# A change to a kernel

A Trainium2 kernel in raw Bass. Each change is traced through the code before it is run; then its result is given, and at the end why.

## The inputs

From the reference program:

~~~python
kernel_name = 'mk_metaformer_d1_conv_nhwc512_r4_15d77f'
_drawn_inputs = setup_inputs
def setup_inputs(seed: int=0):
    np.random.seed(seed)
    _w = jnp.asarray
    def _rec_inputs():
        import jax
        import jax.numpy as jnp
        _gk = jax.random.key(seed)
        x = -0.000125 + 0.9999 * jax.random.normal(jax.random.fold_in(_gk, 1), (16, 16, 16, 128), jnp.float32)
        return x
    x = _rec_inputs()
    def _L0_conv_setup():
        import jax, jax.numpy as jnp
        import numpy as np
        GROUPS = 8
        STRIDES = (1, 1)
        DILATION = (1, 1)
        key = jax.random.key(seed)
        k1, k2, k3 = jax.random.split(key, 3)
        inputs = jax.random.normal(k1, (16, 16, 16, 128), dtype=jnp.float32)
        kernel = jax.random.normal(k2, (3, 3, 128 // GROUPS, 128), dtype=jnp.float32) * 0.05
        bias = jax.random.normal(k3, (128,), dtype=jnp.float32) * 0.05
        return {'inputs': inputs, 'kernel': kernel, 'bias': bias}
    _L0_conv_all = _L0_conv_setup()
    _L0_conv_in = {k: v for k, v in _L0_conv_all.items() if k in ('kernel', 'bias')}
    del _L0_conv_all
    def _L0_ffn_setup():
        import jax, jax.numpy as jnp
        import numpy as np
        B, S, D, H, E, K = (2, 512, 128, 256, 8, 2)
        def _moe(x, router_w, w_gate, w_up, w_down):
            bsz, seq, d = x.shape
            flat = x.reshape(-1, d)
            logits = flat @ router_w.T
            topk_vals, topk_idx = jax.lax.top_k(logits, K)
            topk_w = jax.nn.softmax(topk_vals, axis=-1)
            s = flat.shape[0]
            dense_w = jnp.zeros((s, E), dtype=flat.dtype).at[jnp.arange(s)[:, None], topk_idx].add(topk_w)
            g = jnp.einsum('sd,edh->esh', flat, w_gate)
            u = jnp.einsum('sd,edh->esh', flat, w_up)
            y = jnp.einsum('esh,ehd->esd', jax.nn.silu(g) * u, w_down)
            out = jnp.einsum('esd,se->sd', y, dense_w)
            return out.reshape(bsz, seq, d)
        key = jax.random.key(seed)
        k1, k2, k3, k4, k5 = jax.random.split(key, 5)
        return {'x': jax.random.normal(k1, (B, S, D), dtype=jnp.float32), 'router_w': jax.random.normal(k2, (E, D), dtype=jnp.float32) * D ** (-0.5), 'w_gate': jax.random.normal(k3, (E, D, H), dtype=jnp.float32) * D ** (-0.5), 'w_up': jax.random.normal(k4, (E, D, H), dtype=jnp.float32) * D ** (-0.5), 'w_down': jax.random.normal(k5, (E, H, D), dtype=jnp.float32) * H ** (-0.5)}
    _L0_ffn_all = _L0_ffn_setup()
    _L0_ffn_in = {k: v for k, v in _L0_ffn_all.items() if k in ('router_w', 'w_gate', 'w_up', 'w_down')}
    del _L0_ffn_all
    return {'x': x, 'L0_conv_kernel': _L0_conv_in['kernel'], 'L0_conv_bias': _L0_conv_in['bias'], 'L0_ffn_router_w': _L0_ffn_in['router_w'], 'L0_ffn_w_gate': _L0_ffn_in['w_gate'], 'L0_ffn_w_up': _L0_ffn_in['w_up'], 'L0_ffn_w_down': _L0_ffn_in['w_down']}
def setup_inputs(seed=0):
    import zlib
    import numpy as np
    out = dict(_drawn_inputs(seed))
    spreads = {}
    factors = {}
    for name, (base, spread) in spreads.items():
        noise = np.random.default_rng([zlib.crc32(name.encode()), seed]).standard_normal(out[name].shape)
        drawn = base * np.exp(spread * noise) if base else spread * noise
        out[name] = jnp.asarray(drawn.astype(out[name].dtype))
    for name, factor in factors.items():
        out[name] = (out[name] * factor).astype(out[name].dtype)
    return out
~~~

## The kernel

This version passes the check below. Parts that the changes do not touch are left out, as marked.

~~~python
from contextlib import ExitStack
import numpy as np
import concourse.bass as bass
from concourse import mybir
ALU = mybir.AluOpType
ACT = mybir.ActivationFunctionType
AX = mybir.AxisListType
F32 = mybir.dt.float32
F32R = mybir.dt.float32r
BF16 = mybir.dt.bfloat16
U32 = mybir.dt.uint32
I32 = mybir.dt.int32
P = 128
IMG, HH, WW = 2, 16, 16
PAIRS = HH // 2
N = IMG * HH * WW
TT = N // P
CHUNKS = 8
TOK = CHUNKS * N
E = 8
H = 256
GROUPS = 8
GC = P // GROUPS
CH = 2
HC = P // CH
# ... lines 26 to 39 stand in the diff
TILES = [2 * nt + E - 1 for nt in NT]
SLOTS = [(t + 1) // 2 for t in TILES]
FIRST = [sum(SLOTS[:g]) for g in range(len(SETS))]
# ... lines 43 to 51 stand in the diff
WROW = 2 * 2 * H + 2 * P
RING = 8
# ... lines 54 to 58 left out
def metaformer_moe(nc, x_rows, x_cols, conv_k, conv_b, router, gate_up_w, down_w, out):
    zs = [nc.dram_tensor(f"zs{g}", [E * CAP[g] + P, ROW], F32, kind="Internal").ap() for g in range(len(SETS))]
    yb = nc.dram_tensor("yb", [2 * TOK, P], F32, kind="Internal").ap()
    with ExitStack() as ctx:
        def sb(name, shape, dt=F32):
            return ctx.enter_context(nc.sbuf_tensor(name, shape, dt))
        def sem(name):
            return ctx.enter_context(nc.semaphore(name))
# ... lines 67 to 77 stand in the diff
        own8 = sb("own8", [P, GROUPS, GC])
        own = sb("own", [P, HG, GC])
# ... lines 80 to 82 left out
        spare = sb("spare", [P, max(E * 2 * H, 2 * max(NT) * P)])
        ew = spare[:, 0:E * 2 * H].rearrange("p (e c) -> p e c", e=E)
        yt = spare[:, 0:2 * max(NT) * P].rearrange("p (k t c) -> p k t c", k=2, c=P)
        wall = sb("wall", [P, E * WROW], F32R)
        wall3 = wall[:].rearrange("p (e c) -> p e c", e=E)
        rows = sb("rows", [P, 2, CHUNKS * TT, ROW])
        xt = rows[:, 0, :, 0:P]
        xc = sb("xc", [P, CHUNKS, N])
        xn = [sb(f"xn{b}", [P, CH * IMG, P]) for b in range(2)]
        pad = [sb(f"pad{b}", [P, CH * IMG, PAIRS + 1, WW + 2]) for b in range(2)]
        relu = [sb(f"relu{b}", [P, N]) for b in range(2)]
        bn1, bn2 = sb("bn1", [P, TT, 6]), sb("bn2", [P, TT, 6])
        mv1, mv2 = sb("mv1", [P, CHUNKS * TT, 2]), sb("mv2", [P, CHUNKS * TT, 2])
# ... lines 96 to 109 stand in the diff
        gap, gap_n, th = sb("gap", [P, BT]), sb("gap_n", [P, BT]), sb("th", [P, BT])
        chosen = sb("chosen", [P, 2, BT, E])
        slot_f = sb("slot_f", [P, 2, BT])
        slot = sb("slot", [P, 2, CHUNKS * TT], U32)
# ... lines 114 to 125 left out
        hT = [sb(f"hT{b}", [P, 2, H]) for b in range(2)]
        y = [sb(f"y{b}", [P, 2, P]) for b in range(YB)]
        def bank(name, cols=N):
            return ctx.enter_context(nc.psum_tensor(name, [P, cols], F32))
        ps_z, ps_y0 = bank("ps_z"), bank("ps_y0")
        ps_gu0, ps_gu1 = bank("ps_gu0", 2 * N), bank("ps_gu1", 2 * N)
# ... lines 132 to 138 stand in the diff
            return (ps_h[:], ps_y1[:])[(b - LAST - 1) % 2]
        def logits_of(b):
            cols = (BATCHES[b][1] - BATCHES[b][0]) * TT * E
# ... lines 142 to 150 left out
        x_loaded = [sem(f"x_loaded{n}") for n in range(CHUNKS)]
        xc_loaded = [sem(f"xc_loaded{n}") for n in range(CHUNKS)]
        ck_loaded, bias_loaded, rw_loaded = sem("ck_loaded"), sem("bias_loaded"), sem("rw_loaded")
        ew_loaded = [sem(f"ew_loaded{e}") for e in range(E)]
        down_loaded = sem("down_loaded")
        ident_zeroed, ident_ready, centre_ready = sem("ident_zeroed"), sem("ident_ready"), sem("centre_ready")
        pads_zeroed, neghalf_ready, nulls_ready = sem("pads_zeroed"), sem("neghalf_ready"), sem("nulls_ready")
        iod_ready, upper_ready, ids_ready = sem("iod_ready"), sem("upper_ready"), sem("ids_ready")
        own_ready, ckw_ready = sem("own_ready"), sem("ckw_ready")
        rstd1_warm = sem("rstd1_warm")
        rwT_ready, rwc_ready = sem("rwT_ready"), sem("rwc_ready")
        w_ready_ps, w_hi_ready, w_lo_ready = sem("w_ready_ps"), sem("w_hi_ready"), sem("w_lo_ready")
        bn1_ready, mv1_ready, ve1_ready, rstd1_made, rstd1_ready = (
            sem("bn1_ready"), sem("mv1_ready"), sem("ve1_ready"), sem("rstd1_made"), sem("rstd1_ready"))
        xn_ready, xnT_ready = sem("xn_ready"), sem("xnT_ready")
        pad_even, pad_odd = sem("pad_even"), sem("pad_odd")
        conv_ready, relu_ready, t_ready = sem("conv_ready"), sem("relu_ready"), sem("t_ready")
# ... lines 168 to 175 stand in the diff
        scattered = [sem(f"scattered{n}") for n in range(CHUNKS)]
        table_step, entry_ready, table_ps_ready, table_ready, regions_ready = (
            sem("table_step"), sem("entry_ready"), sem("table_ps_ready"), sem("table_ready"), sem("regions_ready"))
        nulls_stored = [sem(f"nulls_stored{g}") for g in range(len(SETS))]
        zt_loaded = [sem(f"zt_loaded{r}") for r in range(RING)]
        zT_ready, z_hi_ready, z_lo_ready = sem("zT_ready"), sem("z_hi_ready"), sem("z_lo_ready")
        gu_ready, sg_ready, h_ready, hps_ready, hT_ready = (
            sem("gu_ready"), sem("sg_ready"), sem("h_ready"), sem("hps_ready"), sem("hT_ready"))
        yps_ready, y_ready = sem("yps_ready"), sem("y_ready")
        y_stored = [sem(f"y_stored{b}") for b in range(YB)]
        yt_loaded = [sem(f"yt_loaded{i}") for i in range(CHUNKS * TT // PIECE)]
        first_added, rows_ready, out_stored = sem("first_added"), sem("rows_ready"), sem("out_stored")
# ... lines 188 to 197 left out
        def _(sp):
            def load_x(n):
                sp.dma_start(xt[:, n * TT:(n + 1) * TT, :], x_rows[n]).then_inc(x_loaded[n], 16)
            def load_xc(n):
                sp.dma_start(xc[:, n, :], x_cols[n]).then_inc(xc_loaded[n], 16)
# ... lines 203 to 225 stand in the diff
                sp.dma_start(zs[g][E * CAP[g]:E * CAP[g] + P, :], nulls[:]).then_inc(nulls_stored[g], 16)
            def pad_regions(g):
# ... lines 228 to 237 left out
            def load_units(first, last):
                g = SET_OF_UNIT[first]
                i = 2 * (first - FIRST[g])
                held = sum(COUNT[first:last])
# ... lines 242 to 284 left out
        def _(pe):
            def keep_warm(times):
                for _ in range(times):
                    nc.tensor.matmul(ps_y1[:, 0:P], ident[:], ident[:], start=True, stop=True)
            def transpose_x(n):
                pe.wait_ge(xn_ready, n + 1)
                if n >= 2:
                    pe.wait_ge(pad_even, n - 1)
                    pe.wait_ge(pad_odd, n - 1)
                for q in range(TT):
                    last = nc.tensor.transpose(ps_x[n % 2][:, q * P:(q + 1) * P], xn[n % 2][:, q, :], ident[:])
                last.then_inc(xnT_ready, 1)
            def conv(n, h):
# ... lines 298 to 309 left out
                last.then_inc(conv_ready, 1)
            def transpose_t(n):
# ... lines 312 to 317 stand in the diff
            def logits(n):
                b = BATCH_OF[n]
                if n == BATCHES[b][0] and b >= 2:
                    pe.wait_ge(slots_ready, b - 1)
# ... lines 322 to 324 left out
                for t in range(TT):
                    last = nc.tensor.matmul(logits_of(b)[:, (n - BATCHES[b][0]) * TT + t, :],
                                            xc[:, n, t * P:(t + 1) * P], rwc[:], start=True, stop=True)
# ... lines 328 to 336 stand in the diff
                pe.wait_ge(passed_ready, len(SETS) + b - SET_OF_BATCH[b])
                dst = ranks_of(b)
                nc.tensor.matmul(dst, upper[:], mask[:, BT - held:BT + 1, :], start=True, stop=False)
                nc.tensor.matmul(dst, ones[:], passed[:, b:b + 1, :].broadcast_to([P, held + 1, E]),
# ... lines 341 to 345 left out
                last.then_inc(rank_ready, 1)
            def table(g):
                pe.wait_ge(entry_ready, g + 1)
                for c in range(2):
                    last = nc.tensor.matmul(table_of(g)[0:1, c * TILES[g]:(c + 1) * TILES[g]],
                                            entry[0:TILES[g], c:c + 1], ident[0:TILES[g], 0:TILES[g]],
                                            start=True, stop=True)
                last.then_inc(table_ps_ready, 1)
            def experts_of(first, last):
                g = SET_OF_UNIT[first]
                i = 2 * (first - FIRST[g])
                held = sum(COUNT[first:last])
# ... lines 358 to 382 left out
            def transpose_h(u):
                pe.wait_ge(h_ready, u + 1)
                if u == 0:
                    pe.wait_ge(slots_ready, LAST)
# ... lines 387 to 392 left out
            def down(u, at):
                pe.wait_ge(hT_ready, u + 1)
                if u == 1:
                    pe.wait_ge(table_ready, len(SETS))
                if u >= 2:
                    pe.wait_ge(y_ready, u - 1)
                for s in range(COUNT[u]):
                    for j in range(2):
                        last = nc.tensor.matmul(ps_y[u % 2][:, s * P:(s + 1) * P], hT[u % 2][:, s, j * P:(j + 1) * P],
                                                wall[:, bass.ds(at[s] + 4 * H + j * P, P)].bitcast(F32),
                                                start=j == 0, stop=j == 1)
                last.then_inc(yps_ready, 1)
            pe.wait_ge(ident_ready, 1)
            keep_warm(12)
# ... lines 407 to 434 stand in the diff
            transpose_t(CHUNKS - 1)
            rank(LAST)
            at = {}
            pe.wait_ge(pad_even, CHUNKS)
            pe.wait_ge(pad_odd, CHUNKS)
            pe.wait_ge(relu_ready, CH * CHUNKS)
            pe.wait_ge(t_copied, 2 * CHUNKS)
            pe.wait_ge(w_hi_ready, E)
            pe.wait_ge(w_lo_ready, E)
# ... lines 444 to 459 left out
        def _(act):
            def normalise_x(n):
# ... lines 462 to 472 left out
            def pads(n):
                act.wait_ge(xnT_ready, n + 1)
                if n >= 2:
                    act.wait_ge(conv_ready, CH * (n - 1))
                for rows_of, par in parities[:1 if n < DVE_PADS else 2]:
                    nc.scalar.copy(pad[n % 2][rows_of, :, par:par + PAIRS, 1:1 + WW],
                                   ps_x[n % 2][rows_of, :].rearrange(banded, q=CH * IMG, j=PAIRS)
                                   ).then_inc((pad_even, pad_odd)[par], 1)
            def conv_relu(n, h):
                act.wait_ge(conv_ready, CH * n + h + 1)
                if h == 0 and n >= 2:
                    act.wait_ge(t_ready, n - 1)
                for rows_of, par in parities:
                    last = nc.scalar.activation(
                        relu[n % 2][h * HC:(h + 1) * HC, :].rearrange("p (b k m) -> p b k m", b=IMG, k=2)[:, :, par, :],
                        ps_conv[h][rows_of, 0:N // CH].rearrange("p (b m) -> p b m", b=IMG),
                        ACT.Relu, bias=bias[rows_of, h:h + 1])
                last.then_inc(relu_ready, 1)
            def copy_rows(n):
                act.wait_ge(t_rows_ready, n + 1)
                for k in range(2):
                    nc.scalar.copy(rows[:, k, n * TT:(n + 1) * TT, 0:P], ps_t.rearrange("p (t c) -> p t c", t=TT)
                                   ).then_inc(t_copied, 1)
            def row_scalars(b):
# ... lines 497 to 500 left out
                if b >= 1:
                    act.wait_ge(w_ready, b)
                nc.scalar.activation(th[:], gap_n[:], ACT.Tanh, scale=0.5).then_inc(th_ready, 1)
                act.wait_ge(th_ready, b + 1)
                nc.scalar.activation(rows[:, 0, i, WEIGHT], th[:, 0:c], ACT.Identity, bias=half[:, 0:1],
                                     scale=half[:, 0:1])
                nc.scalar.activation(rows[:, 1, i, WEIGHT], th[:, 0:c], ACT.Identity, bias=half[:, 0:1],
# ... lines 508 to 514 stand in the diff
                if u >= 2:
                    act.wait_ge(gu_ready, u - 1)
                nc.scalar.copy(z_hi[u % 2][:].rearrange("p s c -> p (s c)")[:, 0:c], ps_z[:, 0:c]
# ... lines 518 to 533 left out
                last.then_inc(y_ready, 1)
            act.dma_start(ck[:], conv_k).then_inc(ck_loaded, 16)
# ... lines 536 to 566 stand in the diff
                    z_heads(u + 1)
                if u < UNITS:
# ... lines 569 to 572 left out
        def _(dve):
            def stats_x(n):
                dve.wait_ge(x_loaded[n], 16)
                if n >= 1:
                    dve.wait_ge(mv1_ready, n)
                for t in range(TT):
                    nc.vector.bn_stats(bn1[:, t, :], xt[:, n * TT + t, :]).then_inc(bn1_ready, 1)
                dve.wait_ge(bn1_ready, (n + 1) * TT)
                for t in range(TT):
                    last = nc.vector.bn_aggr(mv1[:, n * TT + t, :], bn1[:, t, :])
                last.then_inc(mv1_ready, 1)
            def variance_x(group):
                i = tiles_of(X_GROUPS[group])
                dve.wait_ge(mv1_ready, X_GROUPS[group][1])
                nc.vector.tensor_scalar(ve1[:, i], mv1[:, i, 1], 1.0, EPS_CONV, ALU.mult, ALU.add
                                        ).then_inc(ve1_ready, 1)
            newtons = [0]
            def inverse_root(v, dst):
# ... lines 591 to 596 left out
                for k in range(3):
# ... lines 598 to 602 left out
                    nc.vector.tensor_tensor(scaled[:, 0:c], square[:, 0:c], v, ALU.mult).then_inc(newton_step, 1)
# ... lines 604 to 608 left out
            def shift_x(group):
                i = tiles_of(X_GROUPS[group])
                if group < POOL_GROUPS:
                    dve.wait_ge(rstd1_made, group + 1)
                else:
                    dve.wait_ge(ve1_ready, group + 1)
                    inverse_root(ve1[:, i], rstd1[:, i])
                nc.vector.scalar_tensor_tensor(nmr1[:, i], mv1[:, i, 0], -1.0, rstd1[:, i], ALU.mult, ALU.mult
                                               ).then_inc(rstd1_ready, 1)
            def pad_odds(n):
                rows_of, par = parities[1]
                dve.wait_ge(xnT_ready, n + 1)
                nc.vector.tensor_copy(pad[n % 2][rows_of, :, par:par + PAIRS, 1:1 + WW],
                                      ps_x[n % 2][rows_of, :].rearrange(banded, q=CH * IMG, j=PAIRS)
                                      ).then_inc(pad_odd, 1)
            def residual(n):
                dve.wait_ge(relu_ready, CH * (n + 1))
                dve.wait_ge(xc_loaded[n], 16)
                nc.vector.tensor_tensor(xc[:, n, :], relu[n % 2][:], xc[:, n, :], ALU.add).then_inc(t_ready, 1)
            def stats_t(n):
                dve.wait_ge(t_copied, 2 * n + 1)
                if n >= 1:
                    dve.wait_ge(mv2_ready, n)
                for t in range(TT):
                    nc.vector.bn_stats(bn2[:, t, :], xt[:, n * TT + t, :]).then_inc(bn2_ready, 1)
                dve.wait_ge(bn2_ready, (n + 1) * TT)
                for t in range(TT):
                    last = nc.vector.bn_aggr(mv2[:, n * TT + t, :], bn2[:, t, :])
                last.then_inc(mv2_ready, 1)
            def deviation_t(b):
                i = tiles_of(BATCHES[b])
                dve.wait_ge(mv2_ready, BATCHES[b][1])
                nc.vector.tensor_scalar(ve2[:, i], mv2[:, i, 1], 1.0, EPS_FFN, ALU.mult, ALU.add
                                        ).then_inc(ve2_ready, 1)
                if b >= POOL_BATCHES:
                    dve.wait_ge(ve2_ready, b + 1)
# ... lines 645 to 685 stand in the diff
                nc.vector.tensor_tensor(mask[:, BT - c:BT, :], oh[:, 0, 0:c], oh[:, 1, 0:c], ALU.add
                                        ).then_inc(mask_ready, 1)
            def scale_gap(b):
                c = (BATCHES[b][1] - BATCHES[b][0]) * TT
                dve.wait_ge(gap_made, b + 1)
                if b < POOL_BATCHES:
                    dve.wait_ge(rstd2_made, b + 1)
                if b >= 1:
                    dve.wait_ge(th_ready, b)
                nc.vector.tensor_tensor(gap_n[:, 0:c], gap[:, 0:c], rstd2[:, tiles_of(BATCHES[b])], ALU.mult
                                        ).then_inc(gap_ready, 1)
            def slots(b):
                i, c = tiles_of(BATCHES[b]), (BATCHES[b][1] - BATCHES[b][0]) * TT
                dve.wait_ge(rank_ready, b + 1)
                nc.vector.tensor_tensor(chosen[:, :, 0:c], oh[:, :, 0:c],
                                        ranks_of(b)[:, 0:c, :].rearrange("p (o t) e -> p o t e", o=1)
                                        .broadcast_to([P, 2, c, E]), ALU.mult).then_inc(slot_step, 1)
                dve.wait_ge(slot_step, 2 * b + 1)
                nc.vector.tensor_reduce(slot_f[:, :, 0:c], chosen[:, :, 0:c], AX.X, ALU.add).then_inc(slot_step, 1)
                dve.wait_ge(slot_step, 2 * b + 2)
                nc.vector.tensor_copy(slot[:, :, i], slot_f[:, :, 0:c]).then_inc(slots_ready, 1)
            def pass_on(b):
                c = (BATCHES[b][1] - BATCHES[b][0]) * TT
                done = sum(not closes(a) for a in range(b))
                if done:
                    dve.wait_ge(passed_ready, len(SETS) + done)
                nc.vector.tensor_reduce(held_sum[:], mask[:, BT - c:BT, :].rearrange("p t e -> p e t"), AX.X, ALU.add
                                        ).then_inc(held_summed, 1)
                dve.wait_ge(held_summed, done + 1)
                nc.vector.tensor_tensor(passed[:, b + 1, :], passed[:, b, :], held_sum[:], ALU.add
                                        ).then_inc(passed_ready, 1)
            TABLE_STEPS = 8
            def table(g):
                s, last_b = g * TABLE_STEPS, SETS[g][1] - 1
                dve.wait_ge(rank_ready, last_b + 1)
                nc.vector.tensor_tensor(count[:], ends_of(g), ecap[:, g, :], ALU.subtract).then_inc(table_step, 1)
# ... lines 722 to 735 left out
                nc.vector.tensor_reduce(ends[:], tri_t[:], AX.X, ALU.add).then_inc(table_step, 1)
# ... lines 737 to 741 left out
                nc.vector.tensor_reduce(entry_s[:], passed_by[:], AX.X, ALU.add).then_inc(table_step, 1)
# ... lines 743 to 746 left out
                nc.vector.tensor_scalar(entry[:, 1:2], entry_s[:, 1:2], tile_row[:], float(E * CAP[g]),
                                        ALU.add, ALU.min).then_inc(entry_ready, 1)
            def table_row(g):
                dve.wait_ge(table_ps_ready, g + 1)
# ... lines 751 to 757 stand in the diff
                dve.wait_ge(z_hi_ready, u + 1)
                if u >= 2:
                    dve.wait_ge(gu_ready, u - 1)
                nc.vector.tensor_tensor(z_lo[u % 2][:].rearrange("p s c -> p (s c)")[:, 0:c], ps_z[:, 0:c],
                                        z_hi[u % 2][:].rearrange("p s c -> p (s c)")[:, 0:c].bitcast(F32), ALU.subtract
                                        ).then_inc(z_lo_ready, 1)
            def gated(u):
# ... lines 765 to 767 left out
                for s in range(COUNT[u]):
                    last = nc.vector.scalar_tensor_tensor(
# ... lines 770 to 779 left out
            def add_rows(g, i):
# ... lines 781 to 783 left out
                nc.vector.tensor_tensor(sums, sums, yt[:, 0, i * PIECE:(i + 1) * PIECE, :], ALU.add
                                        ).then_inc(first_added, 1)
                dve.wait_ge(first_added, piece + 1)
                nc.vector.tensor_tensor(sums, sums, yt[:, 1, i * PIECE:(i + 1) * PIECE, :], ALU.add
# ... lines 788 to 793 stand in the diff
                ckw[:].rearrange("p k (a g o) -> p (k a) g o", a=2, g=HG),
# ... lines 795 to 840 stand in the diff
                if u + 1 < UNITS:
                    z_tails(u + 1)
                if u < UNITS:
# ... lines 844 to 855 left out
        def _(pool):
            last_row = [nc.gpsimd.to_reg(E * CAP[g] - 1) for g in range(len(SETS))]
            last_token = nc.gpsimd.to_reg(2 * TOK - 1)
            def rstd_x(group):
                i = tiles_of(X_GROUPS[group])
                pool.wait_ge(ve1_ready, group + 1)
                nc.gpsimd.tensor_tensor(rstd1[:, i], ve1[:, i], neghalf[:, 0:i.stop - i.start], ALU.pow
                                        ).then_inc(rstd1_made, 1)
            def rstd_t(b):
                i = tiles_of(BATCHES[b])
# ... lines 866 to 879 stand in the diff
                        rows[:, k, n * TT + t, :], None, bounds_check=last_row[g], oob_is_err=False
                    ).then_inc(scattered[n], 16)
            def combine_rows(u):
                pool.wait_ge(y_ready, u + 1)
                for s in range(COUNT[u]):
                    nc.gpsimd.indirect_dma_start(
                        yb, bass.IndirectOffsetOnAxis(zt[:, u % RING, s, ID:ID + 1].bitcast(U32), 0),
                        y[u % YB][:, s, :], None, bounds_check=last_token, oob_is_err=False
                    ).then_inc(y_stored[u % YB], 16)
            nc.gpsimd.memset(ident[:], 0.0).then_inc(ident_zeroed, 1)
            nc.gpsimd.memset(neghalf[:], -0.5).then_inc(neghalf_ready, 1)
# ... lines 891 to 893 left out
            nc.gpsimd.affine_select(out=ident[:], in_=ident[:], compare_op=ALU.not_equal, fill=1.0, base=0,
                                    pattern=[[-1, P]], channel_multiplier=1).then_inc(ident_ready, 1)
            nc.gpsimd.memset(centre[:], -1.0 / P).then_inc(centre_ready, 1)
            pool.wait_ge(neghalf_ready, 3)
            nc.gpsimd.tensor_tensor(rstd1[:, 0:1], half[:, 0:1], neghalf[:, 0:1], ALU.pow).then_inc(rstd1_warm, 1)
            pool.wait_ge(centre_ready, 1)
            nc.gpsimd.affine_select(out=centre[:], in_=centre[:], compare_op=ALU.not_equal, fill=1.0 - 1.0 / P, base=0,
                                    pattern=[[-1, P]], channel_multiplier=1).then_inc(centre_ready, 1)
            nc.gpsimd.memset(own8[:], 1.0).then_inc(own_ready, 1)
            pool.wait_ge(own_ready, 1)
            nc.gpsimd.affine_select(out=own8[:], in_=own8[:], compare_op=ALU.is_ge, fill=0.0, base=0,
                                    pattern=[[-GC, GROUPS], [0, GC]], channel_multiplier=1).then_inc(own_ready, 1)
            pool.wait_ge(own_ready, 2)
            nc.gpsimd.affine_select(out=own8[:], in_=own8[:], compare_op=ALU.is_ge, fill=0.0, base=GC - 1,
                                    pattern=[[GC, GROUPS], [0, GC]], channel_multiplier=-1).then_inc(own_ready, 1)
            pool.wait_ge(own_ready, 3)
            nc.gpsimd.tensor_tensor(own[:], own8[:, 0:HG], own8[:, HG:GROUPS], ALU.add).then_inc(own_ready, 1)
            for b in range(2):
                nc.gpsimd.memset(pad[b][:], 0.0).then_inc(pads_zeroed, 1)
            pool.wait_ge(rstd1_warm, 1)
            rstd_x(0)
            nc.gpsimd.memset(ones[:], 1.0).then_inc(upper_ready, 1)
            nc.gpsimd.memset(upper[:], 1.0).then_inc(upper_ready, 1)
            nc.gpsimd.memset(tri[:], 1.0).then_inc(upper_ready, 1)
            pool.wait_ge(upper_ready, 3)
            nc.gpsimd.affine_select(out=upper[:], in_=upper[:], compare_op=ALU.is_gt, fill=0.0, base=0,
                                    pattern=[[1, P]], channel_multiplier=-1).then_inc(upper_ready, 1)
# ... lines 921 to 927 stand in the diff
                               allow_small_or_imprecise_dtypes=True).then_inc(iod_ready, 1)
                nc.gpsimd.iota(passed[:, SETS[g][0], :], pattern=[[CAP[g] // P, E]], base=0, channel_multiplier=0,
                               allow_small_or_imprecise_dtypes=True).then_inc(passed_ready, 1)
                for k in range(2):
                    nc.gpsimd.iota(rows[:, k, tiles_of(SET_CHUNKS[g]), ID].bitcast(I32), pattern=[[1, NT[g]]],
                                   base=GOFF[g] + k * TOK, channel_multiplier=NT[g]).then_inc(ids_ready, 1)
            nc.gpsimd.iota(tile_id[:], pattern=[[0, 1]], base=0, channel_multiplier=1,
                           allow_small_or_imprecise_dtypes=True).then_inc(iod_ready, 1)
            nc.gpsimd.iota(tile_row[:], pattern=[[0, 1]], base=0, channel_multiplier=P,
                           allow_small_or_imprecise_dtypes=True).then_inc(iod_ready, 1)
            nc.gpsimd.memset(mask[:, BT, :], 0.0).then_inc(iod_ready, 1)
            nc.gpsimd.memset(gap_n[:], 0.0).then_inc(iod_ready, 1)
            nc.gpsimd.memset(nulls[:], 0.0).then_inc(nulls_ready, 1)
            pool.wait_ge(nulls_ready, 1)
            nc.gpsimd.memset(nulls[:, ID:ID + 1].bitcast(U32), NOWHERE).then_inc(nulls_ready, 1)
# ... lines 943 to 958 stand in the diff
    from concourse.bass_utils import run_bass_kernel_spmd
    gate, up, down = (np.asarray(w) for w in (L0_ffn_w_gate, L0_ffn_w_up, L0_ffn_w_down))
    x = np.asarray(x)
    tokens = x.reshape(CHUNKS, IMG, PAIRS, 2, WW, P).transpose(0, 1, 3, 2, 4, 5).reshape(CHUNKS, TT, P, P)
# ... lines 963 to 983 left out
~~~

## The check

Each version is built for the chip and then run in the instruction-level simulator with its race detector on. The run must end, and the outputs must be finite and agree with the reference within bounds. A version can fail by a data race, a semaphore race, a deadlock, NaN or inf, wrong values, a read of memory that it has not written, or a refusal by the build. The simulator fills memory that was never written with NaN and refuses most reads of bytes that still belong to an earlier tile.

## Change 1, to the kernel above

~~~diff
--- before.py
+++ after.py
@@ -26,14 +26,13 @@
 HG = GROUPS // CH
 BANDS = 2 * 3
 EPS_CONV, EPS_FFN = 1e-6, 1e-5
-BATCHES = [(0, 1), (1, 2), (2, 4), (4, 6), (6, 8)]
-SETS = [(0, 3), (3, 5)]
+BATCHES = [(n, n + 1) for n in range(CHUNKS)]
+SETS = [(0, 4), (4, 8)]
 LAST = len(BATCHES) - 1
 SET_OF_BATCH = [g for g, (b0, b1) in enumerate(SETS) for _ in range(b0, b1)]
 BATCH_OF = [b for b, (c0, c1) in enumerate(BATCHES) for _ in range(c0, c1)]
-BATCH_AT = {c1 - 1: b for b, (c0, c1) in enumerate(BATCHES)}
 SET_CHUNKS = [(BATCHES[b0][0], BATCHES[b1 - 1][1]) for b0, b1 in SETS]
-BT = 2 * TT
+BT = max(c1 - c0 for c0, c1 in BATCHES) * TT
 NT = [(c1 - c0) * TT for c0, c1 in SET_CHUNKS]
 GOFF = [c0 * N for c0, c1 in SET_CHUNKS]
 CAP = [nt * P + P for nt in NT]
@@ -43,9 +42,9 @@
 UNITS = sum(SLOTS)
 SET_OF_UNIT = [g for g, s in enumerate(SLOTS) for _ in range(s)]
 COUNT = [min(2, TILES[g] - 2 * (u - FIRST[g])) for u, g in enumerate(SET_OF_UNIT)]
-X_GROUPS = [(0, 1), (1, 2), (2, 4), (4, 6), (6, 8)]
+X_GROUPS = [(0, 1), (1, 2), (2, 4), (4, 8)]
 POOL_GROUPS, POOL_BATCHES = 3, 1
-CENTRE_STEP = 3
+EARLY = 4
 DVE_PADS = 2
 ROW = P + 3
 ID, WEIGHT, RSTD = P, P + 1, P + 2
@@ -67,11 +66,11 @@
         ident = sb("ident", [P, P])
         centre = sb("centre", [P, P])
         ones, upper = sb("ones", [P, P], BF16), sb("upper", [P, P], BF16)
-        iod = sb("iod", [P, BT, E])
+        expert_id = sb("expert_id", [P, E])
         ecap = sb("ecap", [P, len(SETS), E])
         tri = sb("tri", [P, E, E])
         tile_id, tile_row = sb("tile_id", [P, 1]), sb("tile_row", [P, 1])
-        neghalf = sb("neghalf", [P, BT])
+        neghalf = sb("neghalf", [P, 4 * TT])
         half = sb("half", [P, 2])
         nulls = sb("nulls", [P, ROW])
         ck = sb("ck", [P, CH * BANDS * 2, GC])
@@ -96,14 +95,11 @@
         ve1, ve2 = sb("ve1", [P, CHUNKS * TT]), sb("ve2", [P, CHUNKS * TT])
         rstd1, rstd2 = sb("rstd1", [P, CHUNKS * TT]), sb("rstd2", [P, CHUNKS * TT])
         nmr1 = sb("nmr1", [P, CHUNKS * TT])
-        guess = [sb(f"guess{b}", [P, BT]) for b in range(2)]
-        square, scaled = sb("square", [P, BT]), sb("scaled", [P, BT])
-        mx, mx2 = sb("mx", [P, BT]), sb("mx2", [P, BT])
-        is_top, is_top2 = sb("is_top", [P, BT, E]), sb("is_top2", [P, BT, E])
-        score, score2 = sb("score", [P, BT, E]), sb("score2", [P, BT, E])
-        best, best2 = sb("best", [P, BT]), sb("best2", [P, BT])
+        guess = [sb(f"guess{b}", [P, 4 * TT]) for b in range(2)]
+        square, scaled = sb("square", [P, 4 * TT]), sb("scaled", [P, 4 * TT])
+        sorted_l = sb("sorted_l", [P, BT, E])
+        sorted_e = sb("sorted_e", [P, BT, E], U32)
         oh = sb("oh", [P, 2, BT, E])
-        rest = sb("rest", [P, BT, E])
         mask = sb("mask", [P, BT + 1, E], BF16)
         held_sum = sb("held_sum", [P, E])
         passed = sb("passed", [P, len(BATCHES), E], BF16)
@@ -132,7 +128,7 @@
         ps_h, ps_y1 = bank("ps_h"), bank("ps_y1")
         ps_x = [ps_z[:], ps_y0[:]]
         ps_conv = [ps_gu0[:, 0:N], ps_gu0[:, N:2 * N]]
-        ps_t, ps_w = ps_gu1[:, 0:N], ps_gu1[:, N:2 * N]
+        ps_t, ps_w = ps_gu1[:, 0:N], [ps_gu1[:, 0:N]] + [ps_gu1[:, N:2 * N]] * (E - 1)
         ps_gu = [ps_gu0[:], ps_gu1[:]]
         ps_y = [ps_y0[:], ps_y1[:]]
         def ps_route(b):
@@ -168,8 +164,8 @@
         t_rows_ready, t_copied, logits_ready = sem("t_rows_ready"), sem("t_copied"), sem("logits_ready")
         bn2_ready, mv2_ready, ve2_ready, rstd2_made, newton_step = (
             sem("bn2_ready"), sem("mv2_ready"), sem("ve2_ready"), sem("rstd2_made"), sem("newton_step"))
-        top_step, oh2_ready, mask_ready, rank_ready, slot_step, slots_ready = (
-            sem("top_step"), sem("oh2_ready"), sem("mask_ready"), sem("rank_ready"),
+        sorted_ready, chosen_ready, oh_ready, mask_ready, rank_ready, slot_step, slots_ready = (
+            sem("sorted_ready"), sem("chosen_ready"), sem("oh_ready"), sem("mask_ready"), sem("rank_ready"),
             sem("slot_step"), sem("slots_ready"))
         held_summed, passed_ready = sem("held_summed"), sem("passed_ready")
         gap_made, gap_ready, th_ready, w_ready = sem("gap_made"), sem("gap_ready"), sem("th_ready"), sem("w_ready")
@@ -203,23 +199,21 @@
             def load_gate_up(e):
                 sp.dma_start(ew[:, e], gate_up_w[:, e]).then_inc(ew_loaded[e], 16)
             load_x(0)
+            load_gate_up(0)
+            load_gate_up(1)
             load_x(1)
+            load_gate_up(2)
             load_x(2)
             load_xc(0)
+            load_gate_up(3)
             load_x(3)
             load_xc(1)
-            load_x(4)
-            load_xc(2)
-            load_x(5)
-            for e in range(3):
-                load_xc(3 + e)
-                load_gate_up(e)
-            load_x(6)
-            load_x(7)
-            load_xc(6)
-            load_xc(7)
-            for e in range(3, E):
-                load_gate_up(e)
+            for n in range(4, CHUNKS):
+                load_x(n)
+                load_gate_up(n)
+                load_xc(n - 2)
+            load_xc(CHUNKS - 2)
+            load_xc(CHUNKS - 1)
             sp.dma_start(wall3[:, :, 4 * H:5 * H].bitcast(F32), down_w).then_inc(down_loaded, 16)
             sp.wait_ge(nulls_ready, 2)
             for g in range(len(SETS)):
@@ -312,6 +306,8 @@
                 pe.wait_ge(t_ready, n + 1)
                 if n >= 1:
                     pe.wait_ge(t_copied, 2 * n)
+                else:
+                    pe.wait_ge(w_lo_ready, 1)
                 for t in range(TT):
                     last = nc.tensor.transpose(ps_t[:, t * P:(t + 1) * P], xc[:, n, t * P:(t + 1) * P], ident[:])
                 last.then_inc(t_rows_ready, 1)
@@ -328,9 +324,9 @@
                 last.then_inc(logits_ready, 1)
             def centre_weights(e):
                 pe.wait_ge(ew_loaded[e], 16)
-                if e >= 1:
+                if e >= 2:
                     pe.wait_ge(w_lo_ready, e)
-                nc.tensor.matmul(ps_w, centre[:], ew[:, e], start=True, stop=True).then_inc(w_ready_ps, 1)
+                nc.tensor.matmul(ps_w[e], centre[:], ew[:, e], start=True, stop=True).then_inc(w_ready_ps, 1)
             def rank(b):
                 held = (BATCHES[b][1] - BATCHES[b][0]) * TT
                 pe.wait_ge(mask_ready, b + 1)
@@ -407,28 +403,35 @@
             pe.wait_ge(rw_loaded, 16)
             pe.wait_ge(centre_ready, 2)
             nc.tensor.matmul(ps_h[:, 0:E], centre[:], rwT[:], start=True, stop=True).then_inc(rwT_ready, 1)
-            keep_warm(8)
+            centre_weights(0)
+            centre_weights(1)
+            keep_warm(4)
             transpose_x(0)
             keep_warm(4)
             pe.wait_ge(ckw_ready, 1)
-            for n in range(CHUNKS):
+            conv(0, 0)
+            centre_weights(2)
+            conv(0, 1)
+            transpose_x(1)
+            centre_weights(3)
+            pe.wait_ge(rwc_ready, 1)
+            logits(0)
+            transpose_t(0)
+            pe.wait_ge(upper_ready, 4)
+            for n in range(1, CHUNKS):
                 conv(n, 0)
-                if n >= 1:
-                    if n == 1:
-                        pe.wait_ge(rwc_ready, 1)
-                        pe.wait_ge(upper_ready, 4)
+                if n >= 2:
                     logits(n - 1)
                     transpose_t(n - 1)
+                else:
+                    rank(0)
                 if n + 1 < CHUNKS:
                     transpose_x(n + 1)
-                e = 2 * (n - CENTRE_STEP)
-                if 0 <= e < E:
-                    centre_weights(e)
                 conv(n, 1)
-                if n - 1 in BATCH_AT:
-                    rank(BATCH_AT[n - 1])
-                if 0 <= e < E:
-                    centre_weights(e + 1)
+                if n >= 2:
+                    rank(n - 1)
+                if EARLY + n - 1 < E:
+                    centre_weights(EARLY + n - 1)
                 if n == SET_CHUNKS[0][1] + 1:
                     table(0)
             logits(CHUNKS - 1)
@@ -508,7 +511,7 @@
                                      scale=half[:, 1:2]).then_inc(w_ready, 1)
             def weight_heads(e):
                 act.wait_ge(w_ready_ps, e + 1)
-                nc.scalar.copy(wall3[:, e, 0:2 * H], ps_w).then_inc(w_hi_ready, 1)
+                nc.scalar.copy(wall3[:, e, 0:2 * H], ps_w[e]).then_inc(w_hi_ready, 1)
             def z_heads(u):
                 c = COUNT[u] * P
                 act.wait_ge(zT_ready, u + 1)
@@ -536,31 +539,38 @@
             act.dma_start(bias[:], conv_b).then_inc(bias_loaded, 16)
             act.dma_start(rwT[:], router).then_inc(rw_loaded, 16)
             act.wait_ge(neghalf_ready, 3)
-            nc.scalar.activation(th[:], neghalf[:], ACT.Silu)
+            nc.scalar.activation(th[:], neghalf[:, 0:BT], ACT.Silu)
+            weight_heads(0)
             normalise_x(0)
+            weight_heads(1)
             act.wait_ge(pads_zeroed, 2)
             pads(0)
             normalise_x(1)
             act.wait_ge(bias_loaded, 16)
-            for n in range(CHUNKS + 1):
-                e = 2 * (n - CENTRE_STEP)
-                if n >= 1:
-                    conv_relu(n - 1, 1)
-                if 0 <= e - 2 < E:
-                    weight_heads(e - 1)
-                if n - 2 in BATCH_AT:
-                    row_scalars(BATCH_AT[n - 2])
-                if 1 <= n < CHUNKS - 1:
-                    normalise_x(n + 1)
-                if n < CHUNKS:
-                    conv_relu(n, 0)
-                if n >= 1:
+            conv_relu(0, 0)
+            weight_heads(2)
+            conv_relu(0, 1)
+            pads(1)
+            weight_heads(3)
+            copy_rows(0)
+            normalise_x(2)
+            for n in range(1, CHUNKS):
+                conv_relu(n, 0)
+                if n >= 2:
                     copy_rows(n - 1)
                 if n + 1 < CHUNKS:
                     pads(n + 1)
-                if 0 <= e < E:
-                    weight_heads(e)
-            row_scalars(LAST)
+                if n == 1:
+                    row_scalars(0)
+                conv_relu(n, 1)
+                if n + 2 < CHUNKS:
+                    normalise_x(n + 2)
+                if EARLY + n - 1 < E:
+                    weight_heads(EARLY + n - 1)
+                if n >= 2:
+                    row_scalars(n - 1)
+            copy_rows(CHUNKS - 1)
+            row_scalars(CHUNKS - 1)
             z_heads(0)
             for u in range(UNITS + 2):
                 if u + 1 < UNITS:
@@ -645,41 +655,29 @@
                     inverse_root(ve2[:, i], rstd2[:, i])
             def closes(b):
                 return b + 1 == SETS[SET_OF_BATCH[b]][1]
-            def over_experts(v, held):
-                return v[:, 0:held].rearrange("p (t o) -> p t o", o=1).broadcast_to([P, held, E])
-            TOP_STEPS = 10
             def top_two(b):
-                s, c = b * TOP_STEPS, (BATCHES[b][1] - BATCHES[b][0]) * TT
+                c0, c = BATCHES[b][0] * TT, (BATCHES[b][1] - BATCHES[b][0]) * TT
+                done = c0 + c
                 logits = logits_of(b)
                 dve.wait_ge(logits_ready, BATCHES[b][1])
-                nc.vector.tensor_reduce(mx[:, 0:c], logits, AX.X, ALU.max).then_inc(top_step, 1)
-                dve.wait_ge(top_step, s + 1)
-                nc.vector.tensor_tensor(is_top[:, 0:c], logits, over_experts(mx, c), ALU.is_equal
-                                        ).then_inc(top_step, 1)
-                dve.wait_ge(top_step, s + 2)
-                nc.vector.tensor_tensor(score[:, 0:c], is_top[:, 0:c], iod[:, 0:c], ALU.mult).then_inc(top_step, 1)
-                dve.wait_ge(top_step, s + 3)
-                nc.vector.tensor_reduce(best[:, 0:c], score[:, 0:c], AX.X, ALU.max).then_inc(top_step, 1)
-                dve.wait_ge(top_step, s + 4)
-                nc.vector.tensor_tensor(oh[:, 0, 0:c], iod[:, 0:c], over_experts(best, c), ALU.is_equal
-                                        ).then_inc(top_step, 1)
-                dve.wait_ge(top_step, s + 5)
-                nc.vector.scalar_tensor_tensor(rest[:, 0:c], oh[:, 0, 0:c], -1e30, logits, ALU.mult, ALU.add
-                                               ).then_inc(top_step, 1)
-                dve.wait_ge(top_step, s + 6)
-                nc.vector.tensor_reduce(mx2[:, 0:c], rest[:, 0:c], AX.X, ALU.max).then_inc(top_step, 1)
-                dve.wait_ge(top_step, s + 7)
-                nc.vector.tensor_tensor(is_top2[:, 0:c], rest[:, 0:c], over_experts(mx2, c), ALU.is_equal
-                                        ).then_inc(top_step, 1)
-                nc.vector.tensor_tensor(gap[:, 0:c], mx[:, 0:c], mx2[:, 0:c], ALU.subtract).then_inc(gap_made, 1)
-                dve.wait_ge(top_step, s + 8)
-                nc.vector.tensor_tensor(score2[:, 0:c], is_top2[:, 0:c], iod[:, 0:c], ALU.mult).then_inc(top_step, 1)
-                dve.wait_ge(top_step, s + 9)
-                nc.vector.tensor_reduce(best2[:, 0:c], score2[:, 0:c], AX.X, ALU.max).then_inc(top_step, 1)
-                dve.wait_ge(top_step, s + 10)
-                nc.vector.tensor_tensor(oh[:, 1, 0:c], iod[:, 0:c], over_experts(best2, c), ALU.is_equal
-                                        ).then_inc(oh2_ready, 1)
-                dve.wait_ge(oh2_ready, b + 1)
+                if b >= 1:
+                    dve.wait_ge(gap_made, b)
+                    dve.wait_ge(oh_ready, b)
+                for t in range(c):
+                    nc.vector.max(sorted_l[:, t, :], logits[:, t, :]).then_inc(sorted_ready, 1)
+                dve.wait_ge(sorted_ready, done)
+                for t in range(c):
+                    nc.vector.max_index(sorted_e[:, t, :], sorted_l[:, t, :], logits[:, t, :]
+                                        ).then_inc(chosen_ready, 1)
+                nc.vector.tensor_tensor(gap[:, 0:c], sorted_l[:, 0:c, 0], sorted_l[:, 0:c, 1], ALU.subtract
+                                        ).then_inc(gap_made, 1)
+                dve.wait_ge(chosen_ready, done)
+                for k in range(2):
+                    last = nc.vector.tensor_tensor(
+                        oh[:, k, 0:c], expert_id[:].rearrange("p (o e) -> p o e", o=1).broadcast_to([P, c, E]),
+                        sorted_e[:, 0:c, k:k + 1].broadcast_to([P, c, E]), ALU.is_equal)
+                last.then_inc(oh_ready, 1)
+                dve.wait_ge(oh_ready, b + 1)
                 if b >= 1:
                     dve.wait_ge(rank_ready, b)
                     dve.wait_ge(held_summed, sum(not closes(a) for a in range(b)))
@@ -751,7 +749,7 @@
                 nc.vector.tensor_copy(tab[g][:], table_of(g)[0:1, 0:2 * TILES[g]]).then_inc(table_ready, 1)
             def weight_tails(e):
                 dve.wait_ge(w_hi_ready, e + 1)
-                nc.vector.tensor_tensor(wall3[:, e, 2 * H:4 * H], ps_w, wall3[:, e, 0:2 * H].bitcast(F32),
+                nc.vector.tensor_tensor(wall3[:, e, 2 * H:4 * H], ps_w[e], wall3[:, e, 0:2 * H].bitcast(F32),
                                         ALU.subtract).then_inc(w_lo_ready, 1)
             def z_tails(u):
                 c = COUNT[u] * P
@@ -788,6 +786,7 @@
                                         ).then_inc(rows_ready, 1)
             stats_x(0)
             variance_x(0)
+            shift_x(0)
             dve.wait_ge(ck_loaded, 16)
             dve.wait_ge(own_ready, 4)
             nc.vector.tensor_tensor(
@@ -795,46 +794,52 @@
                 ck[:].rearrange("p k (g o) -> p k g o", g=1).broadcast_to([P, CH * BANDS * 2, HG, GC]),
                 own[:].rearrange("p (k g) o -> p k g o", k=1).broadcast_to([P, CH * BANDS * 2, HG, GC]),
                 ALU.mult).then_inc(ckw_ready, 1)
-            shift_x(0)
+            weight_tails(0)
+            dve.wait_ge(pads_zeroed, 2)
+            pad_odds(0)
             stats_x(1)
             variance_x(1)
             dve.wait_ge(rwT_ready, 1)
             nc.vector.tensor_copy(rwc[:], ps_h[:, 0:E]).then_inc(rwc_ready, 1)
-            dve.wait_ge(pads_zeroed, 2)
-            pad_odds(0)
+            weight_tails(1)
             shift_x(1)
             stats_x(2)
+            weight_tails(2)
             stats_x(3)
             variance_x(2)
             pad_odds(1)
+            dve.wait_ge(iod_ready, 6 + len(SETS))
+            residual(0)
             shift_x(2)
-            dve.wait_ge(iod_ready, 6 + len(SETS))
-            for n in range(CHUNKS):
-                e = 2 * (n - CENTRE_STEP)
-                if 0 <= e < E:
-                    weight_tails(e)
+            top_two(0)
+            stats_t(0)
+            deviation_t(0)
+            weight_tails(3)
+            slots(0)
+            scale_gap(0)
+            pass_on(0)
+            stats_x(4)
+            for n in range(1, CHUNKS):
                 residual(n)
-                if n - 1 in BATCH_AT:
-                    slots(BATCH_AT[n - 1])
-                    if not closes(BATCH_AT[n - 1]):
-                        pass_on(BATCH_AT[n - 1])
-                if n in (2, 4):
-                    stats_x(n + 2)
-                    stats_x(n + 3)
-                    variance_x(n // 2 + 2)
-                    shift_x(n // 2 + 2)
+                if n >= 2:
+                    slots(n - 1)
+                    if not closes(n - 1):
+                        pass_on(n - 1)
+                if EARLY + n - 1 < E:
+                    weight_tails(EARLY + n - 1)
+                if n <= 3:
+                    stats_x(n + 4)
+                if n == 3:
+                    variance_x(3)
+                    shift_x(3)
+                if n == SET_CHUNKS[0][1]:
+                    table(0)
                 if n == SET_CHUNKS[0][1] + 2:
                     table_row(0)
+                top_two(n)
                 stats_t(n)
-                if n == SET_CHUNKS[0][1]:
-                    table(0)
-                if n in BATCH_AT:
-                    deviation_t(BATCH_AT[n])
-                if 0 <= e < E:
-                    weight_tails(e + 1)
-                if n in BATCH_AT:
-                    top_two(BATCH_AT[n])
-                    scale_gap(BATCH_AT[n])
+                deviation_t(n)
+                scale_gap(n)
             slots(LAST)
             z_tails(0)
             for u in range(UNITS + 2):
@@ -866,14 +871,13 @@
                 pool.wait_ge(ve2_ready, b + 1)
                 nc.gpsimd.tensor_tensor(rstd2[:, i], ve2[:, i], neghalf[:, 0:i.stop - i.start], ALU.pow
                                         ).then_inc(rstd2_made, 1)
-            def dispatch(n, first, last):
+            def dispatch(n):
                 b = BATCH_OF[n]
                 g = SET_OF_BATCH[b]
-                if first == 0:
-                    pool.wait_ge(slots_ready, b + 1)
-                    pool.wait_ge(w_ready, b + 1)
-                    pool.wait_ge(t_copied, 2 * (n + 1))
-                for i in range(first, last):
+                pool.wait_ge(slots_ready, b + 1)
+                pool.wait_ge(w_ready, b + 1)
+                pool.wait_ge(t_copied, 2 * (n + 1))
+                for i in range(2 * TT):
                     t, k = divmod(i, 2)
                     nc.gpsimd.indirect_dma_start(
                         zs[g], bass.IndirectOffsetOnAxis(slot[:, k, n * TT + t:n * TT + t + 1], 0),
@@ -921,7 +925,7 @@
             rstd_x(1)
             nc.gpsimd.affine_select(out=tri[:], in_=tri[:], compare_op=ALU.is_ge, fill=0.0, base=0,
                                     pattern=[[1, E], [-1, E]], channel_multiplier=0).then_inc(iod_ready, 1)
-            nc.gpsimd.iota(iod[:], pattern=[[0, BT], [-1, E]], base=E, channel_multiplier=0,
+            nc.gpsimd.iota(expert_id[:], pattern=[[1, E]], base=0, channel_multiplier=0,
                            allow_small_or_imprecise_dtypes=True).then_inc(iod_ready, 1)
             for g in range(len(SETS)):
                 nc.gpsimd.iota(ecap[:, g, :], pattern=[[CAP[g], E]], base=0, channel_multiplier=0,
@@ -943,16 +947,9 @@
             rstd_x(2)
             rstd_t(0)
             pool.wait_ge(ids_ready, 2 * len(SETS))
-            alone = CHUNKS - 2
-            for n in range(alone):
-                dispatch(n, 0, 2 * TT)
-            u = 0
-            for n in range(alone, CHUNKS):
-                for i in range(0, 2 * TT, 2):
-                    dispatch(n, i, i + 2)
-                    combine_rows(u)
-                    u += 1
-            for u in range(u, UNITS):
+            for n in range(CHUNKS):
+                dispatch(n)
+            for u in range(UNITS):
                 combine_rows(u)
 def kernel(x, L0_conv_kernel, L0_conv_bias, L0_ffn_router_w, L0_ffn_w_gate, L0_ffn_w_up, L0_ffn_w_down):
     import concourse.bacc as bacc
~~~

### Trace

1. Hunks in diff order, with constants N=512, TT=4, E=8, CHUNKS=8.
 - Constants: BATCHES becomes eight single chunks, SETS (0,4),(4,8), BT=4, LAST=7. NT stays [16,16].
 - X_GROUPS becomes (0,1),(1,2),(2,4),(4,8). CENTRE_STEP is replaced by EARLY=4.
 - SBUF: `expert_id` replaces `iod`; `neghalf`, `guess`, `square`, `scaled` become 16 wide; `sorted_l`, `sorted_e` replace the top-two scratch.
 - PSUM: `ps_w[0]` moves to the bank of `ps_t`; `ps_w[1..7]` keep the second half of `ps_gu1`.
 - Semaphores: `sorted_ready`, `chosen_ready`, `oh_ready` replace `top_step`, `oh2_ready`.
 - SP: load order only.
 - PE: wait in `transpose_t(0)`, `centre_weights` waits from e=2, new schedule.
 - ACT: `weight_heads` source, new schedule.
 - DVE: new `top_two`, `weight_tails` source, new schedule.
 - Pool: `dispatch(n)` whole; the iota fills `expert_id`; dispatches all precede combines.

2. SP loads. x 0..3 are explicit and 4..7 are in the loop; gate/up 0..3 explicit and 4..7 in the loop; xc 0,1 explicit, 2..5 in the loop, 6,7 last. Each chunk or expert is loaded once onto its own semaphore.

3. `ps_w[0]` shares a bank with `ps_t`. Could `transpose_t(0)` overwrite weights still being read? The `else` arm has `pe.wait_ge(w_lo_ready, 1)`. `weight_tails(0)` gives that increment after waiting for `w_hi_ready` 1, so both readers are done. `centre_weights(1)` goes to the other bank without a wait, and e=2 waits for `w_lo_ready` 2. Closed.

4. `top_two`. `done` is 4(b+1), and four `max` and four `max_index` increments per batch match it. The next batch rewrites `sorted_l` after `gap_made` b and the previous `chosen_ready`, and `sorted_e` after `oh_ready` b. `oh` of batch b-1 is read by `slots(b-1)`, whose own `slot_step` waits precede `top_two(b)`. Logits are the sole PSUM tensor input of `max`; the Trainium skill's PSUM page exempts the value-load and find-index pair from the one-PSUM-input limit. `expert_id` runs 0..7 and is ready under `iod_ready` 6+2: tri, expert_id, two ecap, tile_id, tile_row, mask, gap_n make 8.

5. Routing banks. `(ps_h[:], ps_y1[:])[(b - LAST - 1) % 2]` with LAST=7 puts even batches in `ps_h`, odd in `ps_y1`. Batch 0 now meets the `rwT` product in `ps_h`; `pe.wait_ge(rwc_ready, 1)` precedes `logits(0)`, so the copy out has finished. `rank(4)` waits for `passed_ready` 2+4-1=5: two iotas and passes from b=0,1,2 give 5. The columns of `table_of` are left out, so whether `logits(5)` spares the first table cannot be read here.

6. Startup, traced for order across engines. DVE: stats, variance and shift of group 0, ckw, `weight_tails(0)`, `pad_odds(0)`. ACT gives `weight_heads(0)` before `normalise_x(0)`, and PE has issued both `centre_weights` before `transpose_x(0)`. `weight_tails(1)` needs `w_hi_ready` 2, given after `normalise_x(0)`; group 0 was shifted already. `weight_tails(2)` needs `weight_heads(2)`, after `conv_relu(0, 0)`. By then `shift_x(1)` has released `normalise_x(1)`. `residual(0)` needs `relu_ready` 2, and ACT reaches it. `shift_x(2)` follows, gating `normalise_x(2)` and `normalise_x(3)`. `slots(0)` needs `rank(0)`, which follows `conv(1, 0)`; both pads of chunk 1 come before it. Startup does not cycle.

7. Loop, n=1. ACT: `conv_relu(1,0)`, `pads(2)`, `row_scalars(0)`, `conv_relu(1,1)`, `normalise_x(3)`, `weight_heads(4)`. DVE: `residual(1)`, `weight_tails(4)`, `stats_x(5)`, `top_two(1)`, `stats_t(1)` and the rest. `stats_t(1)` needs `copy_rows(1)`, which ACT issues at n=2 after `conv_relu(2,0)`; nothing of group 3 lies before that. `rstd1_ready` is now 3, one per shifted group.

8. Loop, n=2, ACT. The order is `conv_relu(2,0)`, `copy_rows(1)`, `pads(3)`, `conv_relu(2,1)`, then `normalise_x(n + 2)`, which is `normalise_x(4)`, then `weight_heads(5)`, then `row_scalars(1)`. Chunk 4 lies in group 3, `(4, 8)`. Who supplies its scale and shift? Only `shift_x(3)` writes `rstd1[:, i]` and `nmr1[:, i]` for tiles 16..31. The body of `normalise_x` is left out, but it takes these values, so a correct wait there is `rstd1_ready` at 4.

9. When does DVE issue `shift_x(3)`? The lines are `if n == 3: variance_x(3); shift_x(3)`. It also needs `stats_x(7)`, which `if n <= 3: stats_x(n + 4)` issues at n=3. So DVE must finish all of n=2 first. At n=2 it issues `residual(2)` (needs `relu_ready` 6, satisfied by `conv_relu(2,1)`), `slots(1)`, `pass_on(1)`, then `weight_tails(5)`, because EARLY+n-1=5. That one does `dve.wait_ge(w_hi_ready, e + 1)`, a wait for 6. The sixth `w_hi_ready` is `weight_heads(5)`, behind `normalise_x(4)` on ACT.

10. Can anything break the circle? ACT waits for `rstd1_ready` 4; DVE, the only issuer, waits for `w_hi_ready` 6; ACT, the only issuer, is stopped. PE can run `centre_weights(5)`, but that gives only `w_ready_ps`. Pool does `rstd_x` for groups 0..2 only. Even past `weight_tails(5)`, DVE at n=3 opens with `residual(3)`, waiting for `relu_ready` 8; ACT has given 6, and `conv_relu(3,0)`, `conv_relu(3,1)` also follow `normalise_x(4)`. A second cycle closes on the same instruction.

11. Is this an existing order? Formerly `normalise_x(4)` came in ACT's iteration 3, after `conv_relu(2,1)`, and group `(4,6)` was shifted by DVE at n=2 after `residual(2)`, needing `relu_ready` 6 only. Moving ACT to `n + 2` and widening the group to four chunks reverse that margin.

12. Remaining places. Pool now issues every dispatch before any combine; with `normalise_x(4)` stuck it never gets past the early chunks. The widened Newton scratch holds the 16 columns of group 3. Neither matters earlier.

13. Forecast: the ACT–DVE cycle between `normalise_x(4)`, `shift_x(3)` and `weight_tails(5)` is met on every schedule, since both queues issue in program order. The hidden wait in `normalise_x` is the one inferred link. The unseen `table_of` placement ranks far behind. The run should stop without finishing.

Verdict before the run: it deadlocks (chance of passing: 4 in 100).

### Result

The version deadlocked.

~~~text
DeadlockException: Deadlock detected!
simulate(): machine quiescent with 6 timeline(s) still parked — deadlock:
  Core 0: DVE waits for ACT, ACT waits for DVE.
  Core 0: DVE is stuck at I-5031 (TensorTensor, kernel.py:752): w_hi_ready (Sem143) is 5 and must be >= 6. ACT I-4249 (TensorCopy, kernel.py:514) would add 1, but comes 5 instructions after I-4243, where ACT is stuck; 2 more instructions would add to it.
  Core 0: ACT is stuck at I-4243 (EventSemaphore, just before kernel.py:472): rstd1_ready (Sem149) is 3 and must be >= 4. DVE I-5149 (TensorScalarPtr, kernel.py:626) would add 1, but comes 74 instructions after I-5031, where DVE is stuck.
  Core 0: SP is stuck at I-89 (TensorLoad, kernel.py:223): regions_ready (Sem190) is 0 and must be >= 1. DVE I-5220 (TensorCopy, kernel.py:720) would add 1, but comes 118 instructions after I-5031, where DVE is stuck; 1 more instruction would add to it.
  Core 0: PL is stuck at I-6037 (EventSemaphore, just before kernel.py:882): w_ready (Sem177) is 1 and must be >= 2. ACT I-4256 (Activation, kernel.py:510) would add 1, but comes 9 instructions after I-4243, where ACT is stuck; 6 more instructions would add to it.
  Core 0: PE is stuck at I-1022 (EventSemaphore, just before kernel.py:289): xn_ready (Sem150) is 4 and must be >= 5. ACT I-4247 (Activation, kernel.py:472) would add 1, but comes 4 instructions after I-4243, where ACT is stuck; 3 more instructions would add to it.
~~~

## Trying a fix

Steps 8 to 10 found this: DVE I-5031 is `weight_tails(5)`, with `w_hi_ready` 5 of 6; ACT I-4243 precedes `normalise_x(4)`, with `rstd1_ready` 3 of 4. Group 3 must be shifted before both `weight_tails(5)` and `residual(3)`; its statistics need only loaded x.

~~~diff
--- before.py
+++ after.py
@@ -828,7 +828,7 @@
                 if EARLY + n - 1 < E:
                     weight_tails(EARLY + n - 1)
-                if n <= 3:
-                    stats_x(n + 4)
-                if n == 3:
+                if n == 1:
+                    for m in range(5, CHUNKS):
+                        stats_x(m)
                     variance_x(3)
                     shift_x(3)
~~~

Chunks 5 to 7 keep their order after `stats_x(4)`, so `mv1_ready` still reaches 8, and `shift_x(3)` precedes both blocking waits of DVE. The x loads printed in SP's queue need no DVE progress. The first `inverse_root` is now 16 columns wide, within the scratch. The larger risk is a fault hidden behind the stop: the unprinted `table_of` columns beside `logits(5)`, or the later expert phase. Passing is still the likelier outcome. Chance of passing: 76 in 100.

The patched version deadlocked.

~~~text
DeadlockException: Deadlock detected!
simulate(): machine quiescent with 7 timeline(s) still parked — deadlock:
  Core 0: PE waits for DVE, DVE waits for PE.
  Core 0: PE is stuck at I-1148 (EventSemaphore, just before kernel.py:322): table_ready (Sem189) is 0 and must be >= 1. DVE I-5379 (TensorCopy, kernel.py:749) would add 1, but comes 43 instructions after I-5310, where DVE is stuck; 1 more instruction would add to it.
  Core 0: DVE is stuck at I-5310 (EventSemaphore, just before kernel.py:667): logits_ready (Sem159) is 5 and must be >= 6. PE I-1152 (Matmult, kernel.py:322) would add 1, but comes 4 instructions after I-1148, where PE is stuck; 2 more instructions would add to it.
[cut]
~~~

### A second try, on top of the first

The first cause held: the `normalise_x(4)` cycle is gone, and a fault it hid now shows. The message is cut after PE and DVE. PE lacks `table_ready` 1 at I-1148, before the matmul of line 322 that would give `logits_ready` 6: `logits(5)`, issued at n=6. DVE, at n=5, lacks that increment in `top_two(5)`; its `table_row(0)` comes only at n=6, `SET_CHUNKS[0][1] + 2`. With one chunk per batch, batch 5 shares `ps_y1` with set 0's last batch, 3; the wait likely protects the table there. Formerly the next batch in that bank held chunks 6 and 7, with `top_two` at n=7. The wait should stay; `table_row(0)` must precede `top_two(5)`. At n=5 it can, since PE issues `table(0)` at the end of n=5, before `logits(5)`.

~~~diff
--- before.py
+++ after.py
@@ -835,5 +835,5 @@
                 if n == SET_CHUNKS[0][1]:
                     table(0)
-                if n == SET_CHUNKS[0][1] + 2:
+                if n == SET_CHUNKS[0][1] + 1:
                     table_row(0)
                 top_two(n)
~~~

At n=5 DVE has passed `residual(5)` and `slots(4)`, so PE has reached `rank(4)`; `table(0)` follows and needs only `entry_ready` 1, given by DVE at n=4. `table_row(0)` can then release `logits(5)` before `top_two(5)` waits for it. No semaphore count changes. What remains untried is the end of the loop and the expert phase, where left-out waits could still clash with the new batch numbers, so a third hidden fault is possible but less likely than a pass. Chance of passing: 80 in 100.

The patched version passed the check.

The patched version passes; it was not run on a chip. Both hunks cure: the first try's hunk broke one cycle, the second try's the other. Given up is the spread of `stats_x(5)` to `stats_x(7)` over three passes. "need only loaded x" is false: `stats_x` also waits for `bn1_ready` and `mv1_ready`, both DVE's own. That group 3 "must be shifted" before `weight_tails(5)` holds only while the group stays whole and ACT keeps `normalise_x(4)` ahead of `weight_heads(5)`. ACT I-4243 is a wait inside `normalise_x(4)`, ahead of its activations, and not one that precedes the call. "likely protects" guessed at left-out lines.

## Why change 1 failed

The rule, from the messages and the code, is that an engine stopped at a wait never reaches its later increment. Before the change, chunks 4 and 5 were shifted at DVE's n=2, and no weight tails were issued before n=3.

The second fault follows the same rule between PE and DVE: the table must be copied out before the batch that is held back for its sake is awaited. The two-chunk batch had let `table_row(0)` come at n=6.

A chip would hang as well: the Trainium skill's hang page names unsatisfiable semaphore waits as a cause (not run).

The trace in hindsight. The forecast was right, and steps 8 to 10 decided it. The trace missed the second deadlock, which stood further on: step 5 asked whether `logits(5)` spares the first table and found no answer in the printed lines, and step 13 ranked that far behind. The first try's run shows a wait for the table there, and `table_row(0)` then came too late for it. The columns of `table_of` stay unread.

Step 11 has two false phrases. "needing `relu_ready` 6 only": the old pass n=2 also ran `slots(1)` before the shift, which waits for `rank_ready` 2, and `residual(2)` waits for `xc_loaded[2]`. "Moving ACT to `n + 2`" as a cause: `normalise_x(4)` follows `conv_relu(2,1)` in both versions; the late four-chunk shift, with `weight_tails(5)` now issued ahead of it, closes the cycle.

Step 3's "without a wait" holds for the bank only: `centre_weights(1)` still waits for `ew_loaded[1]`.

The inferred wait in `normalise_x` (steps 8, 13) is confirmed by ACT's stop.

To carry over. When work is regrouped and per-engine schedules are reordered, list for each group the point where its producer issues the release and the first consumer's wait, and check that no wait before that release needs an increment queued behind that consumer, directly or through another engine.
